# A change to a kernel

A Trainium2 kernel in raw Bass. Each change is traced through the code before it is run; then its result is given, and at the end why.

## The inputs

The reference program's inputs, by name, type and shape:

~~~text
x: float32 [8, 64, 256]
ctx_1024: float32 [8, 1601, 256]
fside_1xSxS2_0: float32 [1, 64, 1601]
L0_xattn_W1: float32 [256, 256]
L0_xattn_b1: float32 [256]
L0_xattn_W2: float32 [256, 256]
L0_xattn_b2: float32 [256]
L0_attn_Wq: float32 [256, 256]
L0_attn_Wk: float32 [256, 256]
L0_attn_Wv: float32 [256, 256]
L0_attn_Wb: float32 [16, 256]
L0_attn_Wo: float32 [256, 256]
L0_attn_conv_q: float32 [256, 4]
L0_attn_conv_k: float32 [256, 4]
L0_attn_conv_v: float32 [256, 4]
L0_attn_o_norm_w: float32 [16]
L0_ffn_gate_w: float32 [16, 256]
L0_ffn_expert_bias: float32 [16]
L0_ffn_w_gate: float32 [16, 256, 256]
L0_ffn_w_up: float32 [16, 256, 256]
L0_ffn_w_down: float32 [16, 256, 256]
L0_ffn_shared_gate_w: float32 [256, 256]
L0_ffn_shared_up_w: float32 [256, 256]
L0_ffn_shared_down_w: float32 [256, 256]
L1_xattn_w_sim: float32 [768]
L1_xattn_b_sim: float32 [1]
L1_xattn_W_qv: float32 [1024, 256]
L1_xattn_b_qv: float32 [256]
L1_attn_Wq: float32 [256, 256]
L1_attn_bq: float32 [256]
L1_attn_Wk: float32 [256, 256]
L1_attn_bk: float32 [256]
L1_attn_Wv: float32 [256, 256]
L1_attn_bv: float32 [256]
L1_attn_Wo: float32 [256, 256]
L1_attn_bo: float32 [256]
L1_ffn_Wr: float32 [8, 256]
L1_ffn_br: float32 [8]
L1_ffn_W1: float32 [8, 1024, 256]
L1_ffn_b1: float32 [8, 1024]
L1_ffn_W2: float32 [8, 256, 1024]
L1_ffn_b2: float32 [8, 256]
~~~

## The kernel

This version passes the check below. Parts that the changes do not touch are left out, as marked.

~~~python
from contextlib import ExitStack
import concourse.bass as bass
from concourse import mybir
F32 = mybir.dt.float32
F32R = mybir.dt.float32r
ALU = mybir.AluOpType
ACT = mybir.ActivationFunctionType
AX = mybir.AxisListType
P = 128
B, S, D = 8, 64, 256
T = B * S
NT = T // P
DC = D // P
KEYS = 1601
KT = -(-KEYS // P)
BANK = 512
KB4 = -(-KEYS // BANK)
H, HD = 16, 16
HC = H // DC
TAPS = 4
E0 = 16
E1, F1 = 8, 1024
FC = F1 // P
OVER = (T - 1) // P
NB = E1 + OVER
# ... lines 26 to 33 left out
C_B1, C_B2, C_CONV, C_ON, C_S1, C_S2, C_S3, C_BQ, C_BK, C_F1 = 0, 2, 4, 28, 30, 32, 34, 36, 38, 40
NCOLS = C_F1 + E1 * FC
XCOLS = C_F1 + NB * FC
# ... lines 37 to 47 left out
def perceiver(nc, x_in, ctx_n, ctx_t, mask_in, w_small, cols_in, rows_in, narrow_in, wqv_in,
              w_ffn0, w_ffn1, b2_in, out, stages):
    with ExitStack() as ctx:
        def sb(name, shape):
            return ctx.enter_context(nc.sbuf_tensor(name, shape, F32))
        def sem(name):
            return ctx.enter_context(nc.semaphore(name))
        X = sb("X", [P, NT, D])
        XN = sb("XN", [P, NT, D])
        XT = sb("XT", [P, DC, T])
# ... lines 58 to 67 left out
        further = ctx.enter_context(nc.sbuf_tensor("further", [1, OVER], mybir.dt.int32))
        stats = sb("stats", [P, NT, 6])
        mv = sb("mv", [P, NT, 2])
        std = sb("std", [P, NT])
# ... lines 72 to 78 stand in the diff
        scratch = nc.dram_tensor("scratch", [2, B, D, S], F32, kind="Internal").ap()
        scratch_beta = nc.dram_tensor("scratch_beta", [B, H, S], F32, kind="Internal").ap()
        def cut(at, *shape):
            n = 1
            for m in shape:
                n *= m
            v = big[:, at:at + n]
            if len(shape) == 2:
                v = v.rearrange("p (a b) -> p a b", a=shape[0])
# ... lines 88 to 98 stand in the diff
        maskP = cut(0, KEYS)
        prob = [cut(1601, KEYS), cut(3202, KEYS)]
        probT = [cut(4804, KT, P), cut(6468, KT, P)]
        QT = cut(8132, DC, T)
# ... lines 103 to 105 left out
        F3, F4 = cut(9156, DC, T), cut(10180, DC, T)
        HQT = cut(11204, DC, T)
# ... lines 108 to 132 left out
        betaT = big[0:H, 11784:11784 + T]
        qsq = cut(11784, DC, T)
        QM = cut(12808, DC * HC // 2, P)
        AT = [cut(3072, H, S), cut(4096, H, S), cut(1024, H, S),
              XN[:].rearrange("p i c -> p (i c)").rearrange("p (h t) -> p h t", h=H)]
# ... lines 138 to 140 left out
        OTr = cut(0, DC, T)
# ... lines 142 to 144 left out
        WG_L = [parts(f"WG_L{r}", 1024 * r, 2, DC, D) for r in range(2)]
        WD_L = [parts(f"WD_L{r}", 2048 + 512 * r, DC, D) for r in range(2)]
        WG_H = [parts(f"WG_H{r}", 3072 + 1024 * r, 2, DC, D) for r in range(2)]
        WD_H = [parts(f"WD_H{r}", 5120 + 512 * r, DC, D) for r in range(2)]
        G = cut(6144, DC, T)
# ... lines 150 to 153 left out
        HT_H = [parts(f"HT_H{r}", 7552 + 1024 * r, DC, T) for r in range(2)]
        HT_L = [parts(f"HT_L{r}", 9600 + 1024 * r, DC, T) for r in range(2)]
        XT_H, XT_L = parts("XT_H", 11648, DC, T), parts("XT_L", 12672, DC, T)
        KM = [cut(0, HC, T), cut(4096, HC, T)]
        QTT = cut(8192, DC, T)
# ... lines 159 to 163 left out
        bkm = cut(13856, HC)
        XD = cut(11264, DC, B, 2 * S)
# ... lines 166 to 175 stand in the diff
        posrow = cut(4736, T)
        diag = cut(5248, NT, P)
        rank, over = cut(5760, NT, E1), cut(5792, NT, E1)
        more, ostart, oend, shift = cut(5824, E1), cut(5832, E1), cut(5840, E1), cut(5848, E1)
        gt3 = cut(5856, E1, OVER)
        low_more = cut(5888, E1, E1)
# ... lines 182 to 190 stand in the diff
            for m in shape:
                n *= m
            v = ctx_nf[:, at:at + n]
            return v.rearrange("p (a b) -> p a b", a=shape[0]) if len(shape) == 2 else v
        before = room(2048, P)
# ... lines 196 to 202 stand in the diff
        order = room(2592, OVER, E1)
        jump = room(2616, E1)
# ... lines 205 to 210 stand in the diff
        ld_cn = [sem(f"ld_cn{r}") for r in range(2)]
        ld_wg = [sem(f"ld_wg{r}") for r in range(2)]
        ld_wd = [sem(f"ld_wd{r}") for r in range(2)]
        ld_we = [sem(f"ld_we{r}") for r in range(2)]
# ... lines 215 to 217 left out
        ln_stat, ln_std, ln_xn, ln_tr, ln_xt = (sem(n) for n in ("ln_stat", "ln_std", "ln_xn", "ln_tr", "ln_xt"))
# ... lines 219 to 241 left out
        gt_ready, gt_act, route_done = sem("gt_ready"), sem("gt_act"), sem("route_done")
# ... lines 243 to 245 left out
            sem(n) for n in ("x_high", "x_low", "wg_high", "wg_low", "wd_high", "wd_low", "h_high", "h_low"))
        f_ready, relu_a, relu_v, y1_ready, y1_taken = (
# ... lines 248 to 253 stand in the diff
        at_ready, at_a = sem("at_ready"), sem("at_a")
        ao_ready, aon_ready, aot_ready, aoc_ready, ay_ready, ay_taken = (
# ... lines 256 to 260 left out
        def turned_context(engine, fills):
            for f in fills:
                if (f % 2 == 0) != (engine is nc.scalar):
# ... lines 264 to 272 left out
                if engine is nc.scalar:
                    nc.scalar.activation(dst, src, ACT.Copy).then_inc(emptied_a, 1)
                else:
                    nc.vector.tensor_copy(dst, src).then_inc(emptied_v, 1)
        def column(at):
            return cols[:, at:at + 1] if isinstance(at, int) else cols[:, bass.ds(at, 1)]
        def bcast(v, shape):
            return v.rearrange("p (n o) -> p n o", o=1).to_broadcast(shape)
        def bcast_mid(v, shape):
            return v.rearrange("p (o n) -> p o n", o=1).to_broadcast(shape)
        @block.sync
        def _(sp):
# ... lines 285 to 321 left out
            if stages > 2:
                sp.wait_ge(xa_done, 2)
                def weights0(e, r, src):
                    if not isinstance(e, int) or e > 1:
# ... lines 326 to 344 left out
            if stages > 5:
                def weights(b, src):
                    r = b % 2
                    sp.dma_start(WE1[r], src[:, 0:2048].rearrange("p (c n) -> p c n", c=DC)).then_inc(ld_we[r], 16)
                    sp.dma_start(WE2[r], src[:, 2048:4096].rearrange("p (c n) -> p c n", c=FC)).then_inc(ld_we[r], 16)
# ... lines 350 to 352 left out
                with sp.Fori(1, E1 // 2) as g:
                    for r in range(2):
                        sp.wait_ge(y1_ready, 2 * g + (r - 1))
                        src = w_ffn1[bass.ds(2 * g + r, 1)].rearrange("e p n -> p (e n)")
                        sp.dma_start(WE1[r], src[:, 0:2048].rearrange("p (c n) -> p c n", c=DC)).then_inc(ld_we[r], 16)
                        sp.dma_start(WE2[r], src[:, 2048:4096].rearrange("p (c n) -> p c n", c=FC)).then_inc(ld_we[r], 16)
# ... lines 359 to 367 left out
        def _(pool):
            n = [0]
            def chain(ins):
                n[0] += 1
                ins.then_inc(pol, 1)
                pool.wait_ge(pol, n[0])
# ... lines 374 to 385 left out
            if stages > 1:
# ... lines 387 to 394 left out
                with pool.Fori(0, S // UNROLL) as g:
                    for r in range(UNROLL):
# ... lines 397 to 400 left out
                        pool.tensor_tensor(one[:, :, HD + 1], u, nega1[:, bass.ds(t + 1, 1)].to_broadcast([P, HD]),
                                           ALU.mult).then_inc(tok_p, 1)
                        pool.tensor_tensor(outer[r % 2], bcast(u, [P, HD, HD]),
                                           KN[:, bass.ds(t, 1)].to_broadcast([P, HD, HD]), ALU.mult).then_inc(tok_p, 1)
                        pool.tensor_tensor(two[:, :, HD + 2], u, nega2[:, bass.ds(t + 2, 1)].to_broadcast([P, HD]),
                                           ALU.mult).then_inc(tok_p, 1)
                        pool.tensor_copy(two[:, :, HD], VB[:, bass.ds(t + 2, 1)].rearrange(
                            "p o m -> p (o m)")).then_inc(tok_p, 1)
            if stages > 2:
                def low_gate(e, r):
                    pool.wait_ge(wg_high, e + 1)
                    pool.tensor_tensor(WG_L[r], WG[r], WG_H[r].bitcast(F32), ALU.subtract).then_inc(wg_low, 1)
                def low_down(e, r):
                    pool.wait_ge(wd_high, e + 1)
                    pool.tensor_tensor(WD_L[r], WD[r], WD_H[r].bitcast(F32), ALU.subtract).then_inc(wd_low, 1)
                low_gate(0, 0)
                low_gate(1, 1)
                with pool.Fori(0, E0 // 2 - 1) as g:
# ... lines 419 to 431 left out
            if stages > 5:
                def count(v, pattern, base=0, channel_multiplier=0):
                    pool.iota(v, pattern=pattern, base=base, channel_multiplier=channel_multiplier,
                              allow_small_or_imprecise_dtypes=True).then_inc(room_made, 1)
# ... lines 436 to 439 left out
                pool.affine_select(out=lower, in_=lower, compare_op=ALU.is_gt, fill=0.0, base=0,
                                   pattern=[[1, E1], [-1, E1]], channel_multiplier=0).then_inc(room_made, 1)
# ... lines 442 to 452 stand in the diff
            def chain(ins):
                n[0] += 1
                ins.then_inc(sca, 1)
                act.wait_ge(sca, n[0])
# ... lines 457 to 461 left out
            def deviation(k, func=None):
# ... lines 463 to 465 left out
                if func is not None:
# ... lines 467 to 470 left out
            def turned_norm(k):
                act.wait_ge(ln_tr, 2 * k + 1)
                act.activation(XT[:, 0], ps[:, 6], ACT.Copy).then_inc(ln_xt, 1)
            def cross(s):
# ... lines 475 to 482 left out
                for p in range(NT):
                    n = NT * s + p
                    for g in range(4):
                        act.wait_ge(pt_ready, 4 * n + g + 1)
                        w = min(4, KT - 4 * g)
                        for j in range(w):
                            k = keys_of(4 * g + j, P)
                            if j == 0 or k < P:
                                full = [i for i in range(w) if keys_of(4 * g + i, P) == P]
                                if j == 0 and full:
                                    last = act.activation(probT[p % 2][:, 4 * g:4 * g + len(full)],
                                                          ps[:, 4 + g % 2, 0:P * len(full)].rearrange(
                                                              "p (a b) -> p a b", b=P), ACT.Copy)
                                if k < P:
                                    last = act.activation(probT[p % 2][0:k, 4 * g + j],
                                                          ps[0:k, 4 + g % 2, P * j:P * (j + 1)], ACT.Copy)
# ... lines 499 to 501 left out
                    elif s:
                        act.wait_ge(small_v, 1)
                        act.activation(batt[0:NT], batt[0:NT], ACT.Exp).then_inc(small_a, 1)
                    if s:
                        act.wait_ge(on_ready, p + 1)
                        q = P * PAIR[n]
                        act.activation(HQT[:, :, q:q + P], ps[:, 7, 0:D].rearrange("p (c q) -> p c q", c=DC),
                                       ACT.Copy).then_inc(on_taken, 1)
            deviation(0, ACT.Exp)
            act.wait_ge(pj_ready, 1)
            act.activation(W21[:, 0], ps[:, 0, 0:D], ACT.Copy).then_inc(pj_a, 1)
            turned_norm(0)
            act.wait_ge(pj_ready, 2)
            act.activation(WFOLD[:, 0], ps[:, 2, 0:D], ACT.Copy).then_inc(pj_a, 1)
# ... lines 516 to 519 left out
            if stages > 1:
# ... lines 521 to 555 left out
                def keep(g):
                    for half in range(2):
                        n8 = UNROLL // 2 * half
                        act.wait_ge(tok, STEPS_V * (UNROLL * g + n8 + UNROLL // 2 - 1) + 4)
                        act.activation(U[:, UNROLL * g + n8:UNROLL * g + n8 + UNROLL // 2],
                                       uu[:, n8:n8 + UNROLL // 2], ACT.Copy).then_inc(u_kept, 1)
                def keys_queries(k):
# ... lines 563 to 572 left out
                    for m in range(DC):
                        h = HC * m + HC // 2 * part
                        act.activation(AT[i][:, h:h + HC // 2],
                                       ps[:, 7, 256 * m:256 * (m + 1)].rearrange("p (h t) -> p h t", t=S),
                                       ACT.Copy).then_inc(kq_taken, 1)
                def turned_u(rows_of, k):
                    act.activation(UT[rows_of].rearrange("p i (h m) -> p m i h", m=HD)[:, 8 * k:8 * (k + 1)],
                                   ps[rows_of, k].rearrange("p (m i h) -> p m i h", m=8, i=NT),
                                   ACT.Copy).then_inc(ut_taken, 1)
# ... lines 582 to 602 left out
                act.activation(OTr[:, 0], ps[:, 4], ACT.Copy, scale=cols[:, C_ON:C_ON + 1]).then_inc(ot_taken, 1)
            if stages > 2:
                norm(2, ACT.Sigmoid)
                act.wait_ge(ln_xt, 6)
                act.activation(XT_H, XT[:], ACT.Copy).then_inc(x_high, 1)
                def high_gate(r, loaded):
                    act.wait_ge(ld_wg[r], loaded)
                    act.activation(WG_H[r], WG[r], ACT.Copy).then_inc(wg_high, 1)
                def hidden(e, r, loaded):
# ... lines 612 to 616 left out
                    for m in range(DC):
                        act.wait_ge(h0_done, 2 * e + (m + 1))
                        act.activation(HT_H[r][:, m], G[:, m], ACT.Copy).then_inc(h_high, 1)
                    act.wait_ge(ld_wd[r], loaded)
                    act.activation(WD_H[r], WD[r], ACT.Copy).then_inc(wd_high, 1)
# ... lines 622 to 625 left out
                with act.Fori(0, E0 // 2 - 1) as g:
# ... lines 627 to 636 left out
            if stages > 4:
# ... lines 638 to 650 left out
                def turned_result(i):
# ... lines 652 to 654 left out
                    act.activation(OAT, ps[:, 5, 0:D].rearrange("p (a b) -> p a b", b=P), ACT.Copy).then_inc(aoc_ready, 1)
                weights_of(0)
                for i in range(NT):
                    for k in range(2):
                        act.wait_ge(at_ready, 2 * i + k + 1)
                        act.activation(PAT[i % 2][:, 4 * k:4 * k + 4], ps[:, 2 + k].rearrange("p (a b) -> p a b", b=P),
                                       ACT.Copy).then_inc(at_a, 1)
                    if i:
                        turned_result(i - 1)
                    if i + 1 < NT:
                        weights_of(i + 1)
                turned_result(NT - 1)
# ... lines 667 to 673 stand in the diff
                            f = 4 * k + i
# ... lines 675 to 696 stand in the diff
            def chain(ins):
                n[0] += 1
                ins.then_inc(vec, 1)
                dve.wait_ge(vec, n[0])
# ... lines 701 to 706 left out
            def normalize(k):
# ... lines 708 to 716 left out
                for i in range(NT):
                    dve.tensor_scalar(XN[:, i], X[:, i], mv[:, i, 0:1], std[:, i:i + 1], ALU.subtract,
                                      ALU.mult).then_inc(ln_xn, 1)
# ... lines 720 to 723 left out
            def cross(s, row_weights=None):
                def scores(p):
# ... lines 726 to 729 left out
                    for j in range(KB4):
# ... lines 731 to 733 left out
                        at = slice(BANK * j, BANK * j + w)
                        dve.wait_ge(sc_ready, KB4 * k + j + 1)
                        if s == 0:
                            dve.scalar_tensor_tensor(prob[p % 2][:, at], ps[:, j, 0:w], crow[:, i:i + 1], maskP[:, at],
                                                     ALU.add, ALU.add).then_inc(sc_taken, 1)
                        else:
                            dve.tensor_scalar(prob[p % 2][:, at], ps[:, j, 0:w], crow[:, i:i + 1], None,
                                              ALU.add).then_inc(sc_taken, 1)
# ... lines 742 to 744 left out
                def finish(p):
# ... lines 746 to 750 left out
                    if s == 0:
                        dve.scalar_tensor_tensor(X[:, i], ps[:, 6, 0:D], rec[:, p:p + 1], X[:, i],
                                                 ALU.mult, ALU.add).then_inc(pv_taken, 1)
# ... lines 754 to 758 left out
                for p in range(NT):
                    if p + 1 < NT:
                        scores(p + 1)
                    elif s:
# ... lines 763 to 784 left out
            dve.tensor_scalar(QT[:, 1], ps[:, 1], SCALE, hscaled[:, 1:2], ALU.mult, ALU.add).then_inc(pj_v, 1)
# ... lines 786 to 790 left out
            if stages > 1:
# ... lines 792 to 834 left out
                def recur(first, end):
                    with dve.Fori(first, end) as g:
                        for r in range(UNROLL):
# ... lines 838 to 842 left out
                            dve.tensor_tensor(state[(r + 1) % 2], state[r % 2], outer[(r + 1) % 2],
                                              ALU.add).then_inc(tok, 1)
# ... lines 845 to 853 left out
                def scale_u(part):
                    t = slice(S // 2 * part, S // 2 * (part + 1))
                    dve.wait_ge(u_kept, S // UNROLL * (part + 1) + 1)
                    dve.tensor_tensor(U[:, t], U[:, t], bcast(nk[:, t], [P, S // 2, HD]), ALU.mult).then_inc(un_ready, 1)
# ... lines 858 to 900 left out
            if stages > 2:
                norm(2)
                dve.wait_ge(x_high, 1)
                dve.tensor_tensor(XT_L, XT[:], XT_H.bitcast(F32), ALU.subtract).then_inc(x_low, 1)
# ... lines 905 to 916 left out
                def split(e, r):
# ... lines 918 to 920 left out
                    for m in range(DC):
                        dve.wait_ge(h_high, 2 * e + (m + 1))
                        dve.tensor_tensor(HT_L[r][:, m], G[:, m], HT_H[r][:, m].bitcast(F32),
                                          ALU.subtract).then_inc(h_low, 1)
                def weigh(e, two_e):
                    for i in range(NT):
# ... lines 927 to 929 left out
                        dve.scalar_tensor_tensor(X[:, i], ps[:, 4 + i // 2, D * (i % 2):D * (i % 2 + 1)], w, X[:, i],
                                                 ALU.mult, ALU.add).then_inc(y0_taken, 1)
# ... lines 932 to 944 left out
            if stages > 3:
                norm(3)
                dve.wait_ge(ln_xt, 8)
                for c in range(DC):
                    dve.tensor_scalar(QT[:, c], XT[:, c], cols[:, C_S3 + c:C_S3 + c + 1],
                                      cols[:, C_S2 + c:C_S2 + c + 1], ALU.mult, ALU.add).then_inc(pj_v, 1)
# ... lines 951 to 955 left out
                def row_weights():
# ... lines 957 to 959 left out
                    dve.tensor_tensor(battv[0:NT], pm, bcast(bsum[0:NT], [NT, 2, S]), ALU.subtract).then_inc(small_v, 1)
# ... lines 961 to 973 left out
                for c in range(DC):
                    dve.tensor_tensor(F4[:, c].rearrange("p (b t) -> p b t", b=B),
                                      XT[:, c].rearrange("p (b t) -> p b t", b=B),
                                      bcast(hcb[:, c], [P, B, S]), ALU.mult).then_inc(bt_ready, 1)
                for i in range(NT):
                    dve.wait_ge(small_pe, 4 + i)
                    chain(dve.tensor_tensor(X[:, i], ps[:, 3 + i, 0:D], X[:, i], ALU.add))
                dve.sem_inc(xa_done, 1)
            if stages > 4:
# ... lines 983 to 985 left out
                for i in range(NT):
                    chain(dve.tensor_tensor(X[:, i], X[:, i], rows[:, R_BO:R_BO + D], ALU.add))
                chain(dve.memset(VM, 0.0))
                dve.wait_ge(qk_ready, DC + 2)
                for h in range(HC):
                    dve.tensor_scalar(KM[1][:, h], ps[:, 3], cols[:, C_BK + 1:C_BK + 2],
                                      headmask[:, h:h + 1], ALU.add, ALU.mult).then_inc(k_v, 1)
                for b in range(B):
                    dve.wait_ge(v_ready, b + 1)
                    for half in range(2):
# ... lines 996 to 998 left out
                        dve.tensor_tensor(VM[q, b, :, HD * half:HD * (half + 1)], src, bias, ALU.add).then_inc(v_taken, 1)
                def scaled(i):
# ... lines 1001 to 1003 left out
                    dve.tensor_tensor(PA[i % 2], sc, bcast(am, [P, H, S]), ALU.subtract).then_inc(sub_done, 1)
                def weighted(i):
# ... lines 1006 to 1012 left out
                    dve.tensor_tensor(ON.rearrange("p (h m) -> p h m", h=H),
                                      ps[:, 4, 0:D].rearrange("p (h m) -> p h m", h=H),
                                      bcast(asum, [P, H, HD]), ALU.mult).then_inc(aon_ready, 1)
                def add(i):
                    dve.wait_ge(ay_ready, i + 1)
                    dve.tensor_tensor(X[:, i], ps[:, 6, 0:D], X[:, i], ALU.add).then_inc(ay_taken, 1)
                scaled(0)
                for i in range(NT):
# ... lines 1021 to 1024 left out
                    if i:
                        add(i - 1)
                add(NT - 1)
                dve.wait_ge(ay_taken, NT)
                dve.sem_inc(xa_done, 1)
            if stages > 5:
                norm(5)
                dve.wait_ge(gt_ready, 2)
                chain(dve.tensor_tensor(lg, ps[:, 4, 0:NT * E1].rearrange("p (a b) -> p a b", a=NT),
                                        bcast_mid(rows[:, R_BR:R_BR + E1], [P, NT, E1]), ALU.add))
                chain(dve.reduce_max(lmax, lg, axis=AX.X))
                chain(dve.tensor_tensor(eq, lg, bcast(lmax, [P, NT, E1]), ALU.is_equal))
                chain(dve.tensor_tensor(eq, eq, index[:], ALU.mult))
# ... lines 1038 to 1043 stand in the diff
                total = ps[:, 4, 96:96 + E1]
                chain(dve.tensor_tensor(gt3, bcast(total, [P, E1, OVER]), full, ALU.is_gt))
                chain(dve.reduce_sum(more, gt3, axis=AX.X))
                chain(dve.tensor_tensor(low_more, bcast_mid(more, [P, E1, E1]), lower, ALU.mult))
                chain(dve.reduce_sum(ostart, low_more, axis=AX.X))
                for ins in (dve.scalar_tensor_tensor(shift, ostart, float(P), jump, ALU.mult, ALU.add),
                            dve.tensor_tensor(oend, ostart, more, ALU.add),
                            dve.tensor_scalar(over, ranks, float(P), None, ALU.is_ge)):
                    ins.then_inc(vec, 1)
                    n[0] += 1
                chain(dve.tensor_tensor(rank, ranks, bcast_mid(own_block, [P, NT, E1]), ALU.add))
                chain(dve.tensor_tensor(over, over, bcast_mid(shift, [P, NT, E1]), ALU.mult))
# ... lines 1056 to 1074 stand in the diff
                dve.tensor_copy(further[:], oexp[0:1]).then_inc(further_ready, 1)
# ... lines 1076 to 1097 stand in the diff
                for j in range(OVER):
                    chain(dve.tensor_tensor(obias, cols[:, C_F1:NCOLS].rearrange("p (e f) -> p f e", e=E1),
                                            bcast_mid(osel[:, j], [P, FC, E1]), ALU.mult))
                    at = NCOLS + FC * j
# ... lines 1102 to 1111 stand in the diff
                                            X[:, i:i + 2].rearrange("p a b -> p (a b)"), ALU.add))
                dve.sem_inc(xa_done, 1)
        @block.tensor
        def _(pe):
            pe.wait_ge(consts, 5)
            def norm(k, wait=True):
                for c in range(DC):
                    for i in range(NT):
                        if c == 0:
                            pe.wait_ge(ln_xn, NT * k + i + 1)
                        last = pe.transpose(ps[:, 6 + c, P * i:P * (i + 1)], XN[:, i, P * c:P * (c + 1)], ident[:])
# ... lines 1123 to 1236 left out
            for i in range(NT):
                terms_of = [(XT[:, c, P * i:P * (i + 1)], hcol[:, c:c + 1]) for c in range(DC)]
# ... lines 1239 to 1245 left out
            if stages > 1:
# ... lines 1247 to 1257 left out
                for i in range(NT):
                    for m in range(DC):
                        at = H * i + HC * m
# ... lines 1261 to 1276 left out
                def turn_u(part):
# ... lines 1278 to 1280 left out
                    for m in range(HD):
                        for half in range(2):
                            at = S * half + S // 2 * part
# ... lines 1284 to 1288 left out
                def outputs(part):
                    pe.wait_ge(ut_taken, 4 + 2 * part)
                    for i in range(NT):
                        pe.wait_ge(kq_masked, NT * part + i + 1)
                        for h in range(H):
                            for half in range(2):
                                at = S * half + S // 2 * part
# ... lines 1296 to 1298 left out
                                last = pe.matmul(ps[q, 2 + i // 2, col:col + HD], AT[i][keys, h, S // 2 * part:],
                                                 UT[keys, i, HD * h:HD * (h + 1)],
                                                 start=(part == 0 and i % 2 == 0 and h == 0), stop=(part == 1),
                                                 skip_group_check=True)
# ... lines 1303 to 1366 left out
            if stages > 3:
# ... lines 1368 to 1388 left out
                for c in range(DC):
                    for i in range(NT):
                        at = B * c + 2 * i
# ... lines 1392 to 1467 left out
            if stages > 5:
                norm(5)
                gates(N_ROUTE, E1, 4)
                pe.wait_ge(route_done, 1)
                pe.wait_ge(room_made, 10)
                for i in range(NT + 1):
                    for k in range(min(i + 1, NT)):
                        at = 64 + E1 * i
                        last = pe.matmul(ps[:, 4, at:at + E1], before if k == i else ones, oh[:, k],
                                         start=(k == 0), stop=(k == min(i, NT - 1)))
                last.then_inc(gt_ready, 1)
# ... lines 1479 to 1520 stand in the diff
                                     start=(i % 2 == 0), stop=False, skip_group_check=True)
                last.then_inc(put_done, 1)
                for i in range(NT):
# ... lines 1524 to 1535 stand in the diff
           L0_attn_Wv, L0_attn_Wb, L0_attn_Wo, L0_attn_conv_q, L0_attn_conv_k, L0_attn_conv_v, L0_attn_o_norm_w,
           L0_ffn_gate_w, L0_ffn_expert_bias, L0_ffn_w_gate, L0_ffn_w_up, L0_ffn_w_down, L0_ffn_shared_gate_w,
# ... lines 1538 to 1544 left out
    def chunked(w):
        w = a(w)
        *lead, r, n = w.shape
# ... lines 1548 to 1550 left out
    def columns(v):
        return a(v).reshape(-1, P).T
# ... lines 1553 to 1556 left out
    arrays = {
        "x": chunked(a(x).reshape(T, D)),
# ... lines 1559 to 1577 left out
        "w_ffn1": np.concatenate([
            chunked(turned(L1_ffn_W1)).reshape(E1, P, DC * F1), chunked(turned(L1_ffn_W2)).reshape(E1, P, FC * D)], axis=2),
# ... lines 1580 to 1583 left out
    args = [nc.dram_tensor(f"in_{k}", v.shape, F32, kind="ExternalInput").ap() for k, v in arrays.items()]
# ... lines 1585 to 1588 left out
~~~

## The check

Each version is built for the chip and then run in the instruction-level simulator with its race detector on. The run must end, and the outputs must be finite and agree with the reference within bounds. A version can fail by a data race, a semaphore race, a deadlock, NaN or inf, wrong values, a read of memory that it has not written, or a refusal by the build. The simulator fills memory that was never written with NaN and refuses most reads of bytes that still belong to an earlier tile.

## Change 1, to the kernel above

~~~diff
--- before.py
+++ after.py
@@ -72,7 +72,9 @@
         warm = sb("warm", [P, 1])
         big_at = -(-nc.sbuf_base // 32) * 32
         big = sb("big", [P, 14336])
+        ctx_t_at = -(-nc.sbuf_base // 32) * 32
         CTX_T = sb("CTX_T", [P, 2, 2, DC, KEYS])
+        ctx_n_at = -(-nc.sbuf_base // 32) * 32
         CTX_N = sb("CTX_N", [P, 2, 2, KT, D])
         ps = ctx.enter_context(nc.psum_tensor("ps", [P, 8, BANK], F32))
         psf = ps[:].rearrange("p b n -> p (b n)")
@@ -88,11 +90,13 @@
             elif len(shape) == 3:
                 v = v.rearrange("p (a b c) -> p a b c", a=shape[0], b=shape[1])
             return v
-        def parts(name, at, *shape):
+        def parts(name, at, *shape, room_at=big_at):
             n = 1
             for m in shape:
                 n *= m
-            t = nc.alloc_sbuf_tensor_at(name, [P, n], F32R, offset=big_at + 4 * at)
+            t = nc.alloc_sbuf_tensor_at(name, [P, n], F32R, offset=room_at + 4 * at)
+            if len(shape) == 1:
+                return t[:]
             if len(shape) == 2:
                 return t[:].rearrange("p (a b) -> p a b", a=shape[0])
             return t[:].rearrange("p (a b c) -> p a b c", a=shape[0], b=shape[1])
@@ -166,10 +170,14 @@
         VM = CTX_N[:].rearrange("p a b c k -> p (a b c k)")[:, 0:B * H * HD].rearrange(
             "p (b h m) -> p b h m", b=B, h=HC)
         HF = cut(0, FC, P)
-        XG = [cut(1024, DC, P), cut(1280, DC, P)]
+        XG = cut(1024, DC, 2 * P)
         YB = [cut(1536, D), cut(1792, D)]
-        PG = [cut(2048, NT, P), cut(2560, NT, P)]
-        PS = [cut(3072, T), cut(3584, T)]
+        HF_H, HF_L = parts("HF_H", 2048, FC, P), parts("HF_L", 3072, FC, P)
+        PG = parts("PG", 6272, NT, 2 * P)
+        XN_H, XN_L = parts("XN_H", 7296, NT, D), parts("XN_L", 8320, NT, D)
+        PS = [parts(f"PS{r}", 9344 + 512 * r, T) for r in range(2)]
+        YB_H = [parts(f"YB_H{r}", 10368 + 256 * r, D) for r in range(2)]
+        YB_L = [parts(f"YB_L{r}", 10880 + 256 * r, D) for r in range(2)]
         lg, oh, eq = cut(4096, NT, E1), cut(4128, NT, E1), cut(4160, NT, E1)
         lmax, lmin = cut(4192, NT), cut(4196, NT)
         ohT = big[0:E1, 4200:4200 + T]
@@ -182,9 +190,9 @@
         ended = cut(5952, OVER, E1)
         oexp = cut(5976, OVER)
         pos = cut(5984, NT)
-        posm = cut(6000, NB, NT)
-        osel = cut(6048, OVER, E1)
-        obias = cut(6080, FC, E1)
+        posm = cut(6144, NB + 1, NT)
+        osel = cut(6000, OVER, E1)
+        obias = cut(6024, FC, E1)
         ctx_nf = CTX_N[:].rearrange("p a b c k -> p (a b c k)")
         def room(at, *shape):
             n = 1
@@ -196,7 +204,7 @@
         ones = room(2176, P)
         slots = room(2304, P)
         slotcol = room(2432, NB)
-        first_slot = room(2448, NB, NT)
+        first_slot = room(2624, NB + 1, NT)
         lower = room(2496, E1, E1)
         own_block = room(2560, E1)
         full = room(2568, E1, OVER)
@@ -205,6 +213,8 @@
         ctx_tf = CTX_T[:].rearrange("p a b c k -> p (a b c k)")
         WE1 = [ctx_tf[:, at:at + 2048].rearrange("p (c n) -> p c n", c=DC) for at in (0, 8192)]
         WE2 = [ctx_tf[:, at:at + 2048].rearrange("p (c n) -> p c n", c=FC) for at in (2048, 10240)]
+        WE2_H = [parts(f"WE2_H{r}", 4096 + 2048 * r, FC, D, room_at=ctx_n_at) for r in range(2)]
+        WE2_L = [parts(f"WE2_L{r}", at, FC, D, room_at=ctx_t_at) for r, at in ((0, 2048), (1, 10240))]
         WQV = ctx_tf[:, 4096:6144].rearrange("p (c n) -> p c n", c=2 * NT)
         ld_x, ld_w, ld_mask, ld_rest = sem("ld_x"), sem("ld_w"), sem("ld_mask"), sem("ld_rest")
         ld_ct = [sem(f"ld_ct{r}") for r in range(2)]
@@ -248,6 +258,8 @@
             sem(n) for n in ("f_ready", "relu_a", "relu_v", "y1_ready", "y1_taken"))
         room_made, pg_ready, xg_ready, xg_taken, ps_ready, put_done, further_ready = (
             sem(n) for n in ("room_made", "pg_ready", "xg_ready", "xg_taken", "ps_ready", "put_done", "further_ready"))
+        xn_high, xn_low, we_high, we_low, hf_high_a, hf_low, y1_high, y1_low = (
+            sem(n) for n in ("xn_high", "xn_low", "we_high", "we_low", "hf_high_a", "hf_low", "y1_high", "y1_low"))
         qk_ready, q_taken, k_a, k_v = sem("qk_ready"), sem("q_taken"), sem("k_a"), sem("k_v")
         xd_ready, v_ready, v_taken = sem("xd_ready"), sem("v_ready"), sem("v_taken")
         as_ready, sub_done, pa_ready = sem("as_ready"), sem("sub_done"), sem("pa_ready")
@@ -442,11 +454,18 @@
                 pool.memset(ones, 1.0).then_inc(room_made, 1)
                 count(slots, [[1, P]])
                 count(slotcol, [[P, NB]], channel_multiplier=1)
-                count(first_slot, [[P, NB], [0, NT]])
+                count(first_slot, [[P, NB + 1], [0, NT]])
                 count(own_block, [[P, E1]])
                 count(full, [[0, E1], [P, OVER]], base=P)
                 count(order, [[1, OVER], [0, E1]])
                 count(jump, [[-P, E1]], base=P * (E1 - 1))
+                def low_part(b, r):
+                    pool.wait_ge(we_high, b + 1)
+                    pool.tensor_tensor(WE2_L[r], WE2[r], WE2_H[r].bitcast(F32), ALU.subtract).then_inc(we_low, 1)
+                low_part(0, 0)
+                with pool.Fori(0, NB // 2) as g:
+                    for r in range(2):
+                        low_part(2 * g + (r + 1), 1 - r)
         @block.scalar
         def _(act):
             n = [0]
@@ -667,7 +686,13 @@
             if stages > 5:
                 norm(5)
                 act.wait_ge(route_done, 2)
-                def body(b, r):
+                def high_part(r, loaded):
+                    act.wait_ge(ld_we[r], loaded)
+                    act.activation(WE2_H[r], WE2[r], ACT.Copy).then_inc(we_high, 1)
+                def gathered(pair):
+                    act.wait_ge(xg_ready, pair + 1)
+                    act.activation(XG, ps[:, 2].rearrange("p (c q) -> p c q", c=DC), ACT.Copy).then_inc(xg_taken, 1)
+                def body(b, r, pair, loaded):
                     for k in range(2):
                         act.wait_ge(f_ready, 4 * b + (2 * k + 1))
                         for i in range(2):
@@ -675,22 +700,26 @@
                             last = act.activation(HF[:, f], ps[:, 4 * k, P * i:P * (i + 1)], ACT.Relu,
                                                   bias=column(FC * b + (C_F1 + f)))
                         last.then_inc(relu_a, 1)
-                    if not (isinstance(b, int) and b == NB - 1):
-                        act.wait_ge(xg_ready, b + 2)
-                        act.activation(XG[1 - r], ps[:, 2, 0:DC * P].rearrange("p (c q) -> p c q", c=DC),
-                                       ACT.Copy).then_inc(xg_taken, 1)
+                        act.wait_ge(relu_a, 2 * b + (k + 1))
+                        act.activation(HF_H[:, 4 * k:4 * k + 2], HF[:, 4 * k:4 * k + 2], ACT.Copy).then_inc(hf_high_a, 1)
+                    if r == 1:
+                        gathered(pair + 1)
+                    if loaded is not None:
+                        high_part(1 - r, loaded)
                     act.wait_ge(y1_ready, b + 1)
-                    act.activation(YB[r], ps[:, 3, 0:D], ACT.Copy).then_inc(y1_taken, 1)
-                act.wait_ge(xg_ready, 1)
-                act.activation(XG[0], ps[:, 2, 0:DC * P].rearrange("p (c q) -> p c q", c=DC),
-                               ACT.Copy).then_inc(xg_taken, 1)
-                body(0, 0)
+                    act.activation(YB[r], ps[:, 3, 0:D], ACT.Copy)
+                    act.activation(YB_H[r], ps[:, 3, 0:D], ACT.Copy).then_inc(y1_high, 1)
+                act.wait_ge(ln_xn, 6 * NT)
+                act.activation(XN_H, XN[:], ACT.Copy).then_inc(xn_high, 1)
+                high_part(0, 32)
+                gathered(0)
+                body(0, 0, 0, 32)
                 act.wait_ge(ps_ready, 3)
                 with act.Fori(0, E1 // 2) as g:
-                    for r in range(2):
-                        body(2 * g + (r + 1), 1 - r)
-                for b in range(E1 + 1, NB):
-                    body(b, b % 2)
+                    body(2 * g + 1, 1, g, 32 * g + 64)
+                    body(2 * g + 2, 0, g + 1, 32 * g + 64)
+                body(E1 + 1, 1, E1 // 2, 32 * (NB // 2 + 1))
+                body(E1 + 2, 0, E1 // 2 + 1, None)
         @block.vector
         def _(dve):
             n = [0]
@@ -1038,6 +1067,8 @@
                 chain(dve.tensor_reduce(lmin, eq, op=ALU.min, axis=AX.X))
                 chain(dve.tensor_tensor(oh, index[:], bcast(lmin, [P, NT, E1]), ALU.is_equal))
                 dve.sem_inc(route_done, 1)
+                dve.wait_ge(xn_high, 1)
+                dve.tensor_tensor(XN_L, XN[:], XN_H.bitcast(F32), ALU.subtract).then_inc(xn_low, 1)
                 dve.wait_ge(room_made, 10)
                 dve.wait_ge(gt_ready, 3)
                 ranks = ps[:, 4, 64:64 + NT * E1].rearrange("p (a b) -> p a b", a=NT)
@@ -1056,19 +1087,20 @@
                 chain(dve.tensor_tensor(rank, rank, over, ALU.add))
                 chain(dve.tensor_tensor(rank, rank, oh, ALU.mult))
                 chain(dve.reduce_sum(pos, rank, axis=AX.X))
-                chain(dve.tensor_tensor(posm, bcast_mid(pos, [P, NB, NT]), first_slot, ALU.subtract))
-                def gather_map(b, r):
-                    at = posm[:, b] if isinstance(b, int) else posm[:, bass.ds(b, 1)].rearrange("p o n -> p (o n)")
-                    dve.tensor_tensor(PG[r], bcast_mid(slots, [P, NT, P]), bcast(at, [P, NT, P]),
-                                      ALU.is_equal).then_inc(pg_ready, 1)
-                gather_map(0, 0)
+                chain(dve.tensor_tensor(posm, bcast_mid(pos, [P, NB + 1, NT]), first_slot, ALU.subtract))
+                def gather_map(pair):
+                    for half in range(2):
+                        at = (posm[:, 2 * pair + half] if isinstance(pair, int)
+                              else posm[:, bass.ds(2 * pair + half, 1)].rearrange("p o n -> p (o n)"))
+                        dve.tensor_tensor(PG[:, :, P * half:P * (half + 1)], bcast_mid(slots, [P, NT, P]),
+                                          bcast(at, [P, NT, P]), ALU.is_equal).then_inc(pg_ready, 1)
+                gather_map(0)
                 for i in range(NT):
                     chain(dve.tensor_scalar(diag[:, i], ident[:], pos[:, i:i + 1], None, ALU.mult))
                 dve.sem_inc(route_done, 1)
                 dve.wait_ge(gt_ready, 4)
                 chain(dve.tensor_copy(ohT, ps[0:E1, 5]))
                 dve.sem_inc(route_done, 1)
-                gather_map(1, 1)
                 chain(dve.tensor_tensor(ended, bcast_mid(oend, [P, OVER, E1]), order, ALU.is_le))
                 chain(dve.reduce_sum(oexp, ended, axis=AX.X))
                 chain(dve.tensor_scalar(oexp, oexp, float(E1 - 1), None, ALU.min))
@@ -1076,22 +1108,33 @@
                 dve.wait_ge(gt_ready, 5)
                 dve.tensor_copy(posrow, ps[:, 5]).then_inc(ps_ready, 1)
                 dve.wait_ge(ps_ready, 1)
-                def body(b, r):
+                def low_of(k, b, f):
+                    dve.tensor_tensor(HF_L[:, f:f + 2], HF[:, f:f + 2], HF_H[:, f:f + 2].bitcast(F32),
+                                      ALU.subtract).then_inc(hf_low, 1)
+                def body(b, r, pair):
                     for k in range(2):
+                        f0 = 4 * k + 2
                         dve.wait_ge(f_ready, 4 * b + (2 * k + 2))
                         for i in range(2):
-                            f = 4 * k + 2 + i
-                            last = dve.tensor_scalar(HF[:, f], ps[:, 4 * k + 1, P * i:P * (i + 1)],
-                                                     column(FC * b + (C_F1 + f)), 0.0, ALU.add, ALU.max)
+                            last = dve.tensor_scalar(HF[:, f0 + i], ps[:, 4 * k + 1, P * i:P * (i + 1)],
+                                                     column(FC * b + (C_F1 + f0 + i)), 0.0, ALU.add, ALU.max)
                         last.then_inc(relu_v, 1)
+                        dve.wait_ge(hf_high_a, 2 * b + (k + 1))
+                        low_of(k, b, f0 - 2)
+                        dve.wait_ge(relu_v, 4 * b + (2 * k + 1))
+                        dve.tensor_copy(HF_H[:, f0:f0 + 2], HF[:, f0:f0 + 2]).then_inc(relu_v, 1)
+                        dve.wait_ge(relu_v, 4 * b + (2 * k + 2))
+                        low_of(k, b, f0)
                     at = slotcol[:, b:b + 1] if isinstance(b, int) else slotcol[:, bass.ds(b, 1)]
                     if not isinstance(b, int) or b > 1:
                         dve.wait_ge(put_done, b)
                     dve.tensor_scalar(PS[r], posrow, at, None, ALU.is_equal).then_inc(ps_ready, 1)
-                    if not isinstance(b, int) or b + 2 < NB:
-                        dve.wait_ge(xg_ready, b + 1)
-                        gather_map(b + 2, r)
-                body(0, 0)
+                    if r == 0 and not (isinstance(b, int) and b == NB - 1):
+                        dve.wait_ge(xg_ready, pair + 1)
+                        gather_map(pair + 1)
+                    dve.wait_ge(y1_high, b + 1)
+                    dve.tensor_tensor(YB_L[r], YB[r], YB_H[r].bitcast(F32), ALU.subtract).then_inc(y1_low, 1)
+                body(0, 0, 0)
                 chain(dve.tensor_scalar(oexp, oexp, float(-E1), None, ALU.add))
                 chain(dve.tensor_tensor(osel, bcast(oexp, [P, OVER, E1]), bcast_mid(index[:, 0], [P, OVER, E1]),
                                         ALU.is_equal))
@@ -1102,10 +1145,10 @@
                     chain(dve.reduce_sum(cols[:, at:at + FC], obias, axis=AX.X))
                 dve.sem_inc(ps_ready, 1)
                 with dve.Fori(0, E1 // 2) as g:
-                    for r in range(2):
-                        body(2 * g + (r + 1), 1 - r)
-                for b in range(E1 + 1, NB):
-                    body(b, b % 2)
+                    body(2 * g + 1, 1, g)
+                    body(2 * g + 2, 0, g + 1)
+                body(E1 + 1, 1, E1 // 2)
+                body(E1 + 2, 0, E1 // 2 + 1)
                 dve.wait_ge(put_done, NB + 1)
                 for i in range(0, NT, 2):
                     chain(dve.tensor_tensor(X[:, i:i + 2].rearrange("p a b -> p (a b)"), ps[:, 6 + i // 2],
@@ -1479,42 +1522,47 @@
                 for i in range(NT):
                     last = pe.transpose(ps[0:E1, 5, P * i:P * (i + 1)], oh[:, i], ident[:])
                 last.then_inc(gt_ready, 1)
-                def gather(b, r):
-                    pe.wait_ge(pg_ready, b + 1)
+                def gather(pair):
+                    pe.wait_ge(pg_ready, 2 * pair + 2)
                     for c in range(DC):
-                        for i in range(NT):
-                            last = pe.matmul(ps[:, 2, P * c:P * (c + 1)], XN[:, i, P * c:P * (c + 1)], PG[r][:, i],
-                                             start=(i == 0), stop=(i == NT - 1))
+                        terms_of = [(x, i) for i in range(NT) for x in (XN_H, XN_L)]
+                        for k, (x, i) in enumerate(terms_of):
+                            last = pe.matmul(ps[:, 2, 2 * P * c:2 * P * (c + 1)], x[:, i, P * c:P * (c + 1)], PG[:, i],
+                                             start=(k == 0), stop=(k == 2 * NT - 1))
                     last.then_inc(xg_ready, 1)
                 def put(b, r, final):
-                    pe.wait_ge(y1_taken, b + 1)
+                    pe.wait_ge(y1_low, b + 1)
                     pe.wait_ge(ps_ready, b + 2 if isinstance(b, int) and b == 0 else b + 3)
                     for i in range(NT):
-                        last = pe.matmul(ps[:, 6 + i // 2, D * (i % 2):D * (i % 2 + 1)], PS[r][:, P * i:P * (i + 1)],
-                                         YB[r], start=False, stop=final, skip_group_check=True)
+                        for y in (YB_H, YB_L):
+                            last = pe.matmul(ps[:, 6 + i // 2, D * (i % 2):D * (i % 2 + 1)],
+                                             PS[r][:, P * i:P * (i + 1)], y[r],
+                                             start=False, stop=(final and y is YB_L), skip_group_check=True)
                     last.then_inc(put_done, 1)
-                def body(b, r, load):
-                    pe.wait_ge(xg_taken, b + 1)
+                def body(b, r, pair, load):
+                    pe.wait_ge(xg_taken, pair + 1)
                     pe.wait_ge(ld_we[r], load)
                     for k, bank in enumerate((0, 1, 4, 5)):
                         for i in range(2):
                             f = 2 * k + i
                             for c in range(DC):
                                 last = pe.matmul(ps[:, bank, P * i:P * (i + 1)], WE1[r][:, c, P * f:P * (f + 1)],
-                                                 XG[r][:, c], start=(c == 0), stop=(c == DC - 1))
+                                                 XG[:, c, P * r:P * (r + 1)], start=(c == 0), stop=(c == DC - 1))
                         last.then_inc(f_ready, 1)
-                    if not isinstance(b, int) or b + 1 < NB:
-                        gather(b + 1, 1 - r)
+                    if r == 1:
+                        gather(pair + 1)
                     if not isinstance(b, int) or b:
                         put(b - 1, 1 - r, False)
+                    pe.wait_ge(we_low, b + 1)
                     for f in range(FC):
-                        if f % 4 == 0:
-                            pe.wait_ge(relu_a, 2 * b + (f // 4 + 1))
-                        elif f % 4 == 2:
-                            pe.wait_ge(relu_v, 2 * b + (f // 4 + 1))
-                        last = pe.matmul(ps[:, 3, 0:D], HF[:, f], WE2[r][:, f], start=(f == 0), stop=(f == FC - 1))
+                        if f % 2 == 0:
+                            pe.wait_ge(hf_low, 4 * b + (f // 2 + 1))
+                        for k, (h, w) in enumerate(((HF_H, WE2_H), (HF_H, WE2_L), (HF_L, WE2_H))):
+                            last = pe.matmul(ps[:, 3, 0:D], h[:, f], w[r][:, f], start=(f == 0 and k == 0),
+                                             stop=(f == FC - 1 and k == 2))
                     last.then_inc(y1_ready, 1)
-                gather(0, 0)
+                pe.wait_ge(xn_low, 1)
+                gather(0)
                 pe.wait_ge(route_done, 3)
                 for i in range(NT):
                     last = pe.matmul(ps[:, 6 + i // 2, D * (i % 2):D * (i % 2 + 1)], ohT[:, P * i:P * (i + 1)], b2e[:],
@@ -1524,12 +1572,12 @@
                     last = pe.matmul(ps[:, 5, P * i:P * (i + 1)], ones, diag[:, i], start=True, stop=True)
                 last.then_inc(gt_ready, 1)
                 pe.wait_ge(ps_ready, 1)
-                body(0, 0, 32)
+                body(0, 0, 0, 32)
                 with pe.Fori(0, E1 // 2) as g:
-                    for r in range(2):
-                        body(2 * g + (r + 1), 1 - r, 32 * g + 32 * (r + 1))
-                for b in range(E1 + 1, NB):
-                    body(b, b % 2, 32 * (b // 2 + 1))
+                    body(2 * g + 1, 1, g, 32 * g + 32)
+                    body(2 * g + 2, 0, g + 1, 32 * g + 64)
+                body(E1 + 1, 1, E1 // 2, 32 * (E1 // 2 + 1))
+                body(E1 + 2, 0, E1 // 2 + 1, 32 * (E1 // 2 + 2))
                 put(NB - 1, (NB - 1) % 2, True)
 STAGES = 6
 def kernel(x, ctx_1024, fside_1xSxS2_0, L0_xattn_W1, L0_xattn_b1, L0_xattn_W2, L0_xattn_b2, L0_attn_Wq, L0_attn_Wk,
~~~

### Trace

1. Diff in order.
- Allocation: `ctx_t_at` and `ctx_n_at` record base addresses; `parts` gains `room_at` and a 1-D form.
- Views of `big`: `XG` becomes one [DC, 256] buffer. `HF_H`, `HF_L`, `PG`, `XN_H`, `XN_L`, `PS`, `YB_H` and `YB_L` are F32R. `posm`, `osel` and `obias` move.
- Room views: `first_slot` goes to 2624 with NB + 1 rows. `WE2_H` lies in CTX_N and `WE2_L` in CTX_T.
- Semaphores: eight new ones, `xn_high` to `y1_low`.
- Pool: `low_part` makes `WE2_L`, once for each of the NB experts.
- Scalar: `high_part`, `gathered`, high parts of HF and YB, and `XN_H`.
- Vector: `XN_L` right after the first `route_done`; gather maps in pairs; low parts of HF and YB.
- Tensor: gather in pairs of blocks (bank 2); split products in bank 3 and banks 6 and 7.

2. Sizes. T = 512, NT = 4, DC = 2, FC = 8, OVER = 511 // 128 = 3, NB = 11. In words of `big`: HF 0–1024, XG 1024–1536, YB 1536–2048, HF_H 2048–3072, HF_L 3072–4096. The routing views run 4096–6088: osel 6000–6024, obias 6024–6088. Then posm 6144–6192, PG 6272–7296, XN_H 7296–8320, XN_L 8320–9344, PS 9344–10368, YB_H 10368–10880, YB_L 10880–11392. The printed views are disjoint and end below 14336.

3. Context areas. CTX_T holds 2·2·2·1601 = 12808 words, and `WE2_L` ends at 10240 + 2048 = 12288. CTX_N holds 2·2·13·256 = 13312 words, and `WE2_H` ends at 8192. `jump` ends at 2624, where `first_slot` starts; it ends at 2672. Both bases are rounded to 32 in the same way as `big_at`. No overlap appears among the room views.

4. Does `WE2_L[r]` destroy something? It has the addresses of `WE2[r]` (2048 and 10240), so `pool.tensor_tensor(WE2_L[r], WE2[r], ...)` works in place, with equal patterns. The high part has read WE2 by then, because `pool.wait_ge(we_high, b + 1)` stands before it. The next load into that slot, for expert 2, waits `y1_ready` ≥ 1, which follows the tensor engine's wait on `we_low`. That closes for the printed loads.

5. Start of the routing stage on the vector queue. After `oh` is computed the lines are `dve.sem_inc(route_done, 1)`, then `dve.wait_ge(xn_high, 1)`, then the `XN_L` subtraction. At that point `route_done` is 1. The second increment stands much later, after the `diag` loop: `for i in range(NT): chain(... diag ...)` followed by `dve.sem_inc(route_done, 1)`. The third follows the copy to `ohT`.

6. Who raises `xn_high`? Only `act.activation(XN_H, XN[:], ACT.Copy).then_inc(xn_high, 1)` on the scalar queue. Its own wait, `act.wait_ge(ln_xn, 6 * NT)`, asks for 24, and the vector engine's normalization of stage 5 brings the count to 24 (tensor side: `NT * k + i + 1` with k = 5, i = 3). That wait can be met.

7. What stands before that activation on the scalar queue? The context lines are `norm(5)` and `act.wait_ge(route_done, 2)`. The `def` blocks that follow emit nothing where they stand. The first emitted lines afterwards are the `ln_xn` wait and the `XN_H` activation. So the scalar engine must see `route_done` at 2 before it can make `XN_H`.

8. Could another increment lift `route_done` to 2? The printed increments are the three on the vector queue. The printed tensor waits agree with a start from zero: `pe.wait_ge(route_done, 1)` guards `oh`, and `pe.wait_ge(route_done, 3)` guards `ohT`. An extra earlier increment would let the tensor engine read `oh` before it is written. A hidden extra increment is therefore not consistent with the passing version.

9. Values by hand. Vector: `route_done` = 1, stopped at `xn_high` ≥ 1 with `xn_high` = 0. Scalar: stopped at `route_done` ≥ 2 with `route_done` = 1. Tensor: reads `oh`, fills bank 4, raises `gt_ready`, may do the transposes of `oh`, then stops at `pe.wait_ge(xn_low, 1)`, which needs the vector engine. Pool: finishes the iotas and stops at `we_high` ≥ 1, which needs `high_part(0, 32)` behind the same scalar wait. The sync loop stops at `y1_ready` ≥ 1. Each engine has its own instruction stream and they meet only through semaphores, as the Trainium skill's "Trainium Architecture — The Big Picture" states; nothing steps past a queue's wait. The cycle is scalar to vector to scalar, on every schedule.

10. Remaining places, briefly. Pairs: body 0 uses pair 0; odd b = 1, 3, 5, 7, 9 gather pairs 1 to 5. The last map reads posm rows 10 and 11, and posm has 12 rows. `xg_taken` ≥ pair + 1 matches the takes.

11. `relu_v` now rises twice per k, four times per block: `4 * b + (2 * k + 1)` is 1 and 3 in block 0, then the copies give 2 and 4. `hf_low` also rises four times, in the order f = 0, 2, 4, 6, matching `4 * b + (f // 2 + 1)`. For `y1_high`, YB and YB_H are two activations in strict queue order, and only the second increments. The subtraction also reads YB; whether the detector takes that increment as covering the first activation is left aside, since execution never gets there.

12. Operand legality. PSUM is read by the vector and scalar engines only; the pool operands are in SBUF. Gather outputs are 256 columns, two of them filling bank 2 exactly. F32R results of scalar, vector and pool subtractions have the form of the existing `WG_H` and `WG_L`. Nothing printed points to a build refusal.

13. Weighing. No schedule avoids the circular wait, and it comes before all new work in the expert loop. A possible ordering complaint around YB would lie behind it. The forecast is a hang with the scalar engine at `act.wait_ge(route_done, 2)` and the vector engine at `dve.wait_ge(xn_high, 1)`.

Verdict before the run: it deadlocks (chance of passing: 2 in 100).

### Result

The version deadlocked.

~~~text
DeadlockException: Deadlock detected!
simulate(): machine quiescent with 7 timeline(s) still parked — deadlock:
  Core 0: ACT waits for DVE, DVE waits for ACT.
  The program has branches, so an instruction said to be still to come may never run.
  Core 0: ACT is stuck at I-1445 (EventSemaphore, just before kernel.py:713): route_done (Sem185) is 1 and must be >= 2. DVE I-3327 (EventSemaphore, just before kernel.py:1102) would add 1, but comes 21 instructions after I-3291, where DVE is stuck; 1 more instruction would add to it.
  Core 0: DVE is stuck at I-3291 (TensorTensor, kernel.py:1071): xn_high (Sem211) is 0 and must be >= 1. ACT I-1446 (Activation, kernel.py:713) would add 1, but comes 1 instruction after I-1445, where ACT is stuck.
  Core 0: PL is stuck at I-943 (TensorTensor, kernel.py:464): we_high (Sem213) is 0 and must be >= 1. ACT I-1448 (Activation, kernel.py:691) would add 1, but comes 2 instructions after I-1445, where ACT is stuck; 4 more instructions would add to it.
  Core 0: SP is stuck at I-5702 (FusedRegOps, just before kernel.py:369): y1_ready (Sem202) is 0 and must be >= 1. PE I-5355 (Matmult, kernel.py:1561) would add 1, but comes 66 instructions after I-5282, where PE is stuck; 4 more instructions would add to it.
  Core 0: PE is stuck at I-5282 (EventSemaphore, just before kernel.py:1530): xn_low (Sem212) is 0 and must be >= 1. DVE I-3291 (TensorTensor, kernel.py:1071) would add 1, but DVE is stuck at it.
~~~

## Trying a fix

Steps 7 and 9 found it: ACT I-1445 needs `route_done` 2 before I-1446 can raise `xn_high`, while DVE I-3291 needs `xn_high` 1 before I-3327. Issuing the `XN_H` copy before the `route_done` wait breaks the cycle and keeps that wait for all later ACT work.

~~~diff
--- before.py
+++ after.py
@@ -686,5 +686,4 @@
             if stages > 5:
                 norm(5)
-                act.wait_ge(route_done, 2)
                 def high_part(r, loaded):
                     act.wait_ge(ld_we[r], loaded)
@@ -712,4 +711,5 @@
                 act.wait_ge(ln_xn, 6 * NT)
                 act.activation(XN_H, XN[:], ACT.Copy).then_inc(xn_high, 1)
+                act.wait_ge(route_done, 2)
                 high_part(0, 32)
                 gathered(0)
~~~

The copy needs only `ln_xn` 24, which the stage 5 normalization supplies before DVE waits. DVE can then reach its second `route_done` increment and release ACT, PE and Pool. The earlier write to words 7296 to 8320 could meet a reader in left-out lines, and the expert loop has not run yet. Its counts agree by hand: 11 low parts, 6 gathers, `ps_ready` 13 and `put_done` 12. A pass is likely. Chance of passing: 80 in 100.

The patched version passed the check.

The pass confirms that the cycle is gone and the expert loop completes; the version was not run on a chip. The patch cures the fault and drops no part of the change. The kept wait still stands before `high_part(0, 32)`, though no printed line shows the need. The forecast is wrong to let DVE's second `route_done` increment release PE: the wait at which PE was stuck is met by `xn_low`, which is raised before that increment. The worry over words 7296 to 8320 rested on left-out lines.

## Why change 1 failed

The rule is the code's: on a queue, no wait may stand before an increment that another queue needs in order to satisfy that same wait. The old wait was harmless while the vector queue, before its second `route_done` increment, needed nothing that stood behind that wait on the scalar queue.

A chip would hang too. The Trainium skill's "Trainium Architecture — The Big Picture" gives each engine its own stream, and its "Debugging Trainium Hangs" lists an unsatisfiable set of waits as a usual cause.

The trace in hindsight. Steps 5, 6, 7 and 9 decided it, and they hold: they place the scalar wait for 2 before `XN_H` and the vector wait for `xn_high` before the second increment.

Step 1 has one slip: it speaks of "the NB experts", but NB = E1 + OVER = 11 counts blocks, and there are E1 = 8 experts. Recounted: 24 for `ln_xn`, 12 rows of `posm`, 12288 of 12808 words, 11392 of 14336.

Step 8 infers the absence of a hidden `route_done` increment; the message settles it with a value of 1 and two increments still to come. The doubt in step 11, `YB` covered only by the second activation's increment, is still in the patched version. There the simulator accepted it; that alone does not settle it for the chip.

To carry over. When a change makes one engine wait for a product of another, check which waits already stand ahead of that product on the producer's queue, and whether any needs, directly or through other engines, an increment that the waiting engine issues only later.
